# A change to a kernel

A Trainium2 kernel in raw Bass. Each change is traced through the code before it is run; then its result is given, and at the end why.

## The inputs

From the reference program:

~~~python
kernel_name = 'mk_adj_resnorm_d2_adj_r2_bc81e4'
_drawn_inputs = setup_inputs
def setup_inputs(seed: int=0):
    np.random.seed(seed)
    _w = jnp.asarray
    def _rec_inputs():
        import jax
        import jax.numpy as jnp
        _gk = jax.random.key(seed)
        x = -0.0005207 + 1.001 * jax.random.normal(jax.random.fold_in(_gk, 1), (8192, 128), jnp.float32)
        _a = jax.random.bernoulli(jax.random.fold_in(_gk, 2), 0.00195312, (8192, 8192))
        _a = jnp.logical_or(_a, jnp.swapaxes(_a, -1, -2))
        _a = jnp.logical_or(_a, jnp.eye(8192, dtype=bool))
        adj = _a.astype(jnp.int32)
        return (x, adj)
    x, adj = _rec_inputs()
    def _L0_gnn_setup():
        import jax, jax.numpy as jnp
        import numpy as np
        N = 4096
        D_IN = 128
        D_OUT = 128
        NEG_INF = -9000000000000000.0
        key = jax.random.key(seed)
        k1, k2, k3, k4 = jax.random.split(key, 4)
        node_features = jax.random.normal(k1, (N, D_IN), dtype=jnp.float32)
        adjacency_matrix = jax.random.randint(k2, (N, N), 0, 2, dtype=jnp.int32)
        W = jax.random.normal(k3, (D_OUT, D_IN), dtype=jnp.float32) / np.sqrt(D_IN)
        b_W = jnp.zeros((D_OUT,), dtype=jnp.float32)
        a_vec = jax.random.normal(k4, (2 * D_OUT,), dtype=jnp.float32) / np.sqrt(2 * D_OUT)
        b_a = jnp.zeros((1,), dtype=jnp.float32)
        return {'node_features': node_features, 'adjacency_matrix': adjacency_matrix, 'W': W, 'b_W': b_W, 'a_vec': a_vec, 'b_a': b_a}
    _L0_gnn_all = _L0_gnn_setup()
    _L0_gnn_in = {k: v for k, v in _L0_gnn_all.items() if k in ('W', 'b_W', 'a_vec', 'b_a')}
    del _L0_gnn_all
    def _L1_gnn_setup():
        import jax, jax.numpy as jnp
        import numpy as np
        N, IN_DIM, OUT_DIM = (4096, 128, 128)
        NEG_INF = -1000000000.0
        key = jax.random.key(seed)
        k1, k2, k3, k4 = jax.random.split(key, 4)
        X = jax.random.normal(k1, (N, IN_DIM), dtype=jnp.float32)
        A = jax.random.randint(k2, (N, N), 0, 2).astype(jnp.int32)
        W_fc = jax.random.normal(k3, (IN_DIM, OUT_DIM), dtype=jnp.float32) * (1.0 / np.sqrt(IN_DIM))
        b_fc = jnp.zeros((OUT_DIM,), dtype=jnp.float32)
        w_att = jax.random.normal(k4, (2 * OUT_DIM,), dtype=jnp.float32) * (1.0 / np.sqrt(2 * OUT_DIM))
        b_att = jnp.zeros((), dtype=jnp.float32)
        return {'X': X, 'A': A, 'W_fc': W_fc, 'b_fc': b_fc, 'w_att': w_att, 'b_att': b_att}
    _L1_gnn_all = _L1_gnn_setup()
    _L1_gnn_in = {k: v for k, v in _L1_gnn_all.items() if k in ('W_fc', 'b_fc', 'w_att', 'b_att')}
    del _L1_gnn_all
    return {'x': x, 'adj': adj, 'L0_gnn_W': _L0_gnn_in['W'], 'L0_gnn_b_W': _L0_gnn_in['b_W'], 'L0_gnn_a_vec': _L0_gnn_in['a_vec'], 'L0_gnn_b_a': _L0_gnn_in['b_a'], 'L1_gnn_W_fc': _L1_gnn_in['W_fc'], 'L1_gnn_b_fc': _L1_gnn_in['b_fc'], 'L1_gnn_w_att': _L1_gnn_in['w_att'], 'L1_gnn_b_att': _L1_gnn_in['b_att']}
def setup_inputs(seed=0):
    import zlib
    import numpy as np
    out = dict(_drawn_inputs(seed))
    spreads = {'L0_gnn_b_W': (0.0, 0.1), 'L1_gnn_b_fc': (0.0, 0.1)}
    factors = {}
    for name, (base, spread) in spreads.items():
        noise = np.random.default_rng([zlib.crc32(name.encode()), seed]).standard_normal(out[name].shape)
        drawn = base * np.exp(spread * noise) if base else spread * noise
        out[name] = jnp.asarray(drawn.astype(out[name].dtype))
    for name, factor in factors.items():
        out[name] = (out[name] * factor).astype(out[name].dtype)
    return out
~~~

## The kernel

This version passes the check below. Parts that the changes do not touch are left out, as marked.

~~~python
def build_two_layer_gat(nc, x, adj, w0, w0t, b0_col, b0, a12, ba, w1, b1, watt, packer, eye, out):
    import concourse.bass as bass
    from concourse import mybir
    from contextlib import ExitStack
    dt = mybir.dt
    F32, F16, F8 = dt.float32, dt.float16, dt.float8e4
    FLAG = dt.float8e3
    U8, U16, U32, I8, I32 = dt.uint8, dt.uint16, dt.uint32, dt.int8, dt.int32
    ALU, ACT, AX = mybir.AluOpType, mybir.ActivationFunctionType, mybir.AxisListType
    MAX = bass.bass_isa.ReduceOp.max
    ds = bass.ds
    P = 128
    N, D = x.shape
    TILES = N // P
    QUARTERS = 4
    CH = N // QUARTERS
    JQ = CH // P
    JH = TILES // 2
    QK = CH // (2 * P)
    WCOLS = CH // 2
    HALF = D + 1
    COLS = 2 * HALF
# ... lines 23 to 25 left out
    GJ = 8
    NG = TILES // GJ
    SLOPE = 0.2
    EPS = 1e-5
    LO = 2.0 ** 11
    TOP = 2.0 ** 25
    MASK = 0x4040
# ... lines 33 to 39 stand in the diff
    x_tiles = x.rearrange("(k p e) d -> e k p d", p=P, e=2)
    out_tiles = out.rearrange("(k p e) d -> e k p d", p=P, e=2)
    words_dram = nc.dram_tensor("words_dram", (TILES, P, WCOLS), U16, kind="Internal").ap()
    xh_dram = nc.dram_tensor("xh_dram", (TILES, P, 2 * D), F32, kind="Internal").ap()
    def row(dram, t):
        return dram[ds(t, 1)].rearrange("o p d -> p (o d)")
# ... lines 46 to 48 left out
    with ctx:
        def sb(name, shape, dtype):
            return ctx.enter_context(nc.sbuf_tensor(name, shape, dtype))
        def pb(name, shape, dtype):
            return ctx.enter_context(nc.psum_tensor(name, shape, dtype))
        def sem(name):
            return ctx.enter_context(nc.semaphore(name))
        s2_row = sb("s2_row", [P, N], F32)
        wts_pos = sb("wts_pos", [P, TILES, COLS], F16)
        wts_neg = sb("wts_neg", [P, TILES, COLS], F16)
        adj_in = sb("adj_in", [P, QUARTERS, CH], I32)
        h1_all = adj_in[:, :, :].rearrange("p q c -> p (q c)").bitcast(F32).rearrange("p (t d) -> p t d", d=D)
        present = sb("present", [P, QUARTERS, CH], U8)
        words_in = present[:, :, :].rearrange("p q c -> p (q c)").bitcast(U16).rearrange(
            "p (s w) -> p s w", w=WCOLS)
        edges = sb("edges", [P, QUARTERS, CH], U8)
        codes = sb("codes", [P, 2, CH], U8)
        words = sb("words", [P, 2, QK, P], U16)
# ... lines 67 to 71 left out
        scratch = sb("scratch", [P, 2, GJ * D], F32)
        xT_sb = scratch[:, :, :].rearrange("p a f -> p (a f)").rearrange("p (s f) -> p s f", f=XC)
        XBUFS = 4
        acc = sb("acc", [P, 2, 2 * COLS], F32)
        early = NG // 2
        under_masks = masks[:, 1].rearrange("p a k i -> p (a k i)").bitcast(F32)
        slots_pos = [scratch[:, n % 2, :] for n in range(NG)]
        low_wts = wts_pos[:, :, :].rearrange("p t c -> p (t c)").bitcast(F32)
        slots_neg = [under_masks[:, n * GJ * D:(n + 1) * GJ * D] for n in range(early)] + [
# ... lines 81 to 88 stand in the diff
        num = scratch[:, 0, 6 * D:6 * D + HALF]
        guarded = sb("guarded", [P, HALF], F32)
        pre = scratch[:, 0, 4 * D:6 * D].rearrange("p (b d) -> p b d", b=2)
        w0_sb = sb("w0_sb", [P, D], F32)
        h_rhs = sb("h_rhs", [P, D + 2], F32)
        b0_row = sb("b0_row", [P, D], F32)
        w1_sb = sb("w1_sb", [P, D], F32)
        eye_sb = sb("eye_sb", [P, P], F32)
        rep = sb("rep", [P, P], F32)
        x1T_sb = rep
        ones = w0_sb
        b1_row = sb("b1_row", [P, D], F32)
        wdst_row = sb("wdst_row", [P, D], F32)
        mean_row = sb("mean_row", [P, HALF], F32)
        hsum = h_rhs[:, 0:D]
        a12_sb = sb("a12_sb", [P, 2], F32)
        b0_sb = sb("b0_sb", [P, 1], F32)
        dn = sb("dn", [P, 2, TILES, 2], F16)
        ba_sb = sb("ba_sb", [P, 1], F32)
        s12 = sb("s12", [P, TILES, 2], F32)
        s_dst = sb("s_dst", [P, TILES], F32)
# ... lines 110 to 114 left out
        beta = sb("beta", [P, TILES], F32)
        v = sb("v", [P, 2, TILES], F32)
# ... lines 117 to 123 stand in the diff
        minus_half = sb("minus_half", [P, 1], F32)
        iszero = sb("iszero", [P, 1], F32)
        rden = sb("rden", [P, 2], F32)
# ... lines 127 to 129 left out
        rstd = sb("rstd", [P, 2], F32)
        psum = pb("psum", [P, 8, 512], F32)
# ... lines 132 to 137 stand in the diff
        const_in, eye_in, later_in = sem("const_in"), sem("eye_in"), sem("later_in")
        x_in_landed = [sem(f"x_in_landed{k}") for k in range(XSLOTS)]
        small_done, h_rhs_ready = sem("small_done"), sem("h_rhs_ready")
        xT_done, xT_copied = sem("xT_done"), sem("xT_copied")
        h_done, h_added, h_out = sem("h_done"), sem("h_added"), sem("h_out")
        s2_done, s2_copied = sem("s2_done"), sem("s2_copied")
        setup = sem("setup")
        hmax_in, hmax_out = sem("hmax_in"), sem("hmax_out")
        hsum_done, h_summed = sem("hsum_done"), sem("h_summed")
        bias_ready, rows_in, rows_out, exp_out = sem("bias_ready"), sem("rows_in"), sem("rows_out"), sem("exp_out")
        scaled, s12_made = sem("scaled"), sem("s12_made")
# ... lines 149 to 151 left out
        den_step = sem("den_step")
        adj_landed = [sem(f"adj_landed{q}") for q in range(QUARTERS)]
        present_made, signs_made, branch_made = sem("present_made"), sem("signs_made"), sem("branch_made")
        edges_low, edges_high = sem("edges_low"), sem("edges_high")
        pairs_made, codes_made = sem("pairs_made"), sem("codes_made")
        words_turned = [sem("words_turned0"), sem("words_turned1")]
        words_stored = [sem("words_stored0"), sem("words_stored1")]
        masks_made, acc_done, acc_copied = sem("masks_made"), sem("acc_done"), sem("acc_copied")
        x_res_landed = [sem("x_res_landed0"), sem("x_res_landed1")]
        fold, stats_made, veps_made, rstd_made = sem("fold"), sem("stats_made"), sem("veps_made"), sem("rstd_made")
        x1_made, x1T_done, x1T_copied, h1_done = sem("x1_made"), sem("x1T_done"), sem("x1T_copied"), sem("h1_done")
        h1_biased, h1_made, hsum_added = sem("h1_biased"), sem("h1_made"), sem("hsum_added")
# ... lines 164 to 171 stand in the diff
        fold1, stats1, veps1, rstd1, out_made = sem("fold1"), sem("stats1"), sem("veps1"), sem("rstd1"), sem("out_made")
        out_stored = [sem("out_stored0"), sem("out_stored1")]
        act_passed, dve_passed, pe_passed, sp_passed = sem("act_passed"), sem("dve_passed"), sem("pe_passed"), sem("sp_passed")
        block = ctx.enter_context(nc.Block())
        CONSTS = 6
        LATER = 3
        def product(engine, slot, vkind, g, src):
            return engine.tensor_tensor(
                slot.rearrange("p (j d) -> p j d", d=D), src[:, GJ * g:GJ * (g + 1), :],
                vK[:, vkind, GJ * g:GJ * (g + 1)].unsqueeze(2).to_broadcast([P, GJ, D]), ALU.mult)
        def denominator_columns(engine, wts, vkind, g):
            return engine.tensor_copy(wts[:, GJ * g:GJ * (g + 1), :].rearrange("p j (s c) -> p j s c", s=2)[:, :, :, D],
                                      dn[:, vkind, GJ * g:GJ * (g + 1), :])
        def high_half(wts, slot, g, scale):
            return nc.scalar.mul(wts[:, GJ * g:GJ * (g + 1), 0:D], slot.rearrange("p (j d) -> p j d", d=D), scale)
        def low_half(wts, vkind, slot, g):
            denominator_columns(nc.vector, wts, vkind, g)
# ... lines 189 to 201 stand in the diff
            return masks[:, 1 if isinstance(t, int) and t in (2, 3) else 0, b]
        @block.sync
        def _(sp):
            def load_x(c):
                if c >= XSLOTS:
                    sp.wait_ge(xT_done, c - XSLOTS + 1)
# ... lines 208 to 277 left out
            iteration(1)
            iteration(2)
            with sp.Fori(0, (TILES - 8) // 2) as u:
# ... lines 281 to 288 stand in the diff
                             xh_dram[GJ * g:GJ * (g + 1), :, D:2 * D].rearrange("t p d -> p t d")).then_inc(
                    h1_in[g], 16)
            def load_words(t, b, first=False):
                if not first:
                    sp.wait_ge(any_made, t - 1)
                sp.dma_start(words_in[:, b, :], row(words_dram, t)).then_inc(words_landed[b], 16)
            def load_x1(t, b, first=False):
                if first:
                    sp.wait_ge(fold, STEPS0 * (TILES - 1 + b))
                else:
                    sp.wait_ge(fold1, STEPS1 * (t - 1))
                sp.dma_start(x_res[:, b, :], xh_dram[ds(t, 1), :, 0:D].rearrange(
                    "o p d -> p (o d)")).then_inc(x1_landed[b], 16)
# ... lines 302 to 325 stand in the diff
                    load_words(t + 2, b)
                    load_x1(t, b)
                    store_out(b, u)
            for b in range(2):
                load_x1(TILES - 2 + b, b)
                store_out(b, JH - 2)
# ... lines 332 to 336 left out
        def _(act):
# ... lines 338 to 432 left out
            def iteration(n, u=0, last=False):
                copy_acc(n - 1, u)
                if n >= 3:
                    copy_x1T(n - 2, u)
                if not last:
                    make_present(0, n + 3, u)
                    make_present(1, n + 3, u)
                    make_signs(2, n + 3, u)
                    make_present(2, n + 3, u)
                    make_signs(3, n + 3, u)
                    make_present(3, n + 3, u)
                if n == 2:
                    copy_x1T(0)
            iteration(1)
            iteration(2)
# ... lines 448 to 483 stand in the diff
            nc.vector.memset(minus_half[:, :], -0.5)
            nc.vector.memset(eps[:, :], EPS)
            dve.wait_ge(small_done, 1)
            nc.vector.tensor_copy(h_rhs[:, D:D + 2], small_ps[:, 0:2]).then_inc(h_rhs_ready, 1)
            nc.vector.tensor_tensor(cst[:, 8:9], small_ps[:, 2:3], ba_sb[:, 0:1], ALU.add).then_inc(h_rhs_ready, 1)
# ... lines 489 to 554 left out
            def step(ins):
                steps[0] += 1
                ins.then_inc(setup, 1)
                dve.wait_ge(setup, steps[0])
# ... lines 559 to 572 left out
            def scales(layer_done):
                step(nc.vector.tensor_scalar(cst[:, 5:6], cst[:, 1:2], 1e-30, None, ALU.max))
                step(nc.vector.tensor_scalar(cst[:, 5:6].bitcast(I32), cst[:, 5:6].bitcast(I32), 0x7F800000,
                                             None, ALU.bitwise_and))
                step(nc.vector.reciprocal(cst[:, 6:7], cst[:, 5:6]))
                nc.vector.tensor_scalar(cst[:, 8:9], cst[:, 6:7], 1.0 / N, None, ALU.mult)
                step(nc.vector.tensor_scalar(cst[:, 7:8], cst[:, 6:7], TOP, None, ALU.mult))
            def scaled_v(kinds):
                if 1 in kinds:
                    nc.vector.tensor_scalar(vK[:, 1, :], v[:, 1, :], cst[:, 7:8], None, ALU.mult)
                else:
                    nc.vector.tensor_scalar(vK[:, 1, :], v[:, 0, :], cst[:, 7:8], 1.0 / LO, ALU.mult, ALU.mult)
                nc.vector.tensor_scalar(vK[:, 0, :], v[:, 0, :], cst[:, 7:8], None, ALU.mult).then_inc(scaled, 1)
            def scaled_denominators(kinds):
                for kind in kinds:
                    nc.vector.tensor_scalar(vD[:, kind, :], v[:, kind, :], TOP, None, ALU.mult).then_inc(den_step, 1)
                den_steps[0] += len(kinds)
                dve.wait_ge(den_step, den_steps[0])
            def denominators(kinds):
                for kind in kinds:
                    nc.vector.tensor_scalar(dn[:, kind, :, 0], vD[:, kind, :], 1.0 / LO, None, ALU.mult).then_inc(den_step, 1)
                dve.wait_ge(den_step, den_steps[0] + len(kinds))
                for kind in kinds:
                    nc.vector.scalar_tensor_tensor(dn[:, kind, :, 1], dn[:, kind, :, 0], -LO, vD[:, kind, :],
                                                   ALU.mult, ALU.add).then_inc(den_step, 1)
                den_steps[0] += 2 * len(kinds)
                dve.wait_ge(den_step, den_steps[0])
            def unpack(src, dst, odd):
                for q in range(QUARTERS):
                    left = 6 - 2 * q - odd
                    last = nc.vector.tensor_scalar(
                        dst[:, QK * q:QK * (q + 1)].rearrange("p k i -> p (k i)").bitcast(U16),
                        src.rearrange("p k i -> p (k i)"), abs(left), MASK,
                        ALU.logical_shift_left if left >= 0 else ALU.logical_shift_right, ALU.bitwise_and)
                return last
            def make_masks(n, u=0):
                t, b = 2 * u + n, n % 2
                dve.wait_ge(words_turned[b], 16 * (u + n // 2 + 1))
                if n >= 2:
                    dve.wait_ge(acc_done, t - 1)
                unpack(words[:, b], masks[:, b, 1], 0)
                unpack(words[:, b], masks[:, b, 0], 1).then_inc(masks_made, 1)
            den_steps = [0]
# ... lines 616 to 640 stand in the diff
                chained(nc.vector.bn_stats(bn[:, :], pre[:, b, :]))
                dve.sem_inc(dve_passed, 1)
                nc.vector.bn_aggr(mv[:, b, :], bn[:, :]).then_inc(stats, 1)
            def normalise(t, b, ready, made, stored, nth):
# ... lines 645 to 647 left out
                nc.vector.tensor_scalar(xh[:, b, 0:D], pre[:, b, :], mv[:, b, 0:1], rstd[:, b:b + 1],
                                        ALU.subtract, ALU.mult).then_inc(made, 1)
            def finish_h1(n, u=0):
                t, b = 2 * u + n, n % 2
                dve.wait_ge(h1_done, t + 1)
                if n:
# ... lines 654 to 663 stand in the diff
                    dve.wait_ge(lo_pos, n - 1)
                product(nc.vector, slots_pos[n], 0, g, h_all).then_inc(y_pos, 1)
                if n in neg_on_dve:
                    if n >= early + 2:
                        dve.wait_ge(lo_neg, n - 1)
                    product(nc.vector, slots_neg[n], 1, g, h_all).then_inc(y_neg_dve, 1)
# ... lines 670 to 674 left out
            for n in range(NG):
# ... lines 676 to 688 left out
                if n in (2, 4, 7):
                    make_edges_low((2, 4, 7).index(n) + 1)
                if n == 5:
                    dve.wait_ge(lo_neg, early)
                    make_masks(1)
                dve.wait_ge(hi_pos, n + 1)
# ... lines 695 to 719 stand in the diff
                    finish_h1(0)
            iteration(1)
            iteration(2)
# ... lines 723 to 775 stand in the diff
            with dve.Fori(0, (TILES - 4) // 2) as u:
                for k in range(2):
                    iteration1(2 * u + k + 3, 1 - k, u + 2, 16 * u + 48)
            iteration1(TILES - 1, 1, JH, None, last=True)
            iteration1(TILES, 0, JH, None, last=True)
        @block.gpsimd
        def _(pool):
            pool.wait_ge(hmax_in, CHUNKS + 1)
            nc.gpsimd.partition_all_reduce(cst[:, 0:2], cst[:, 0:2], P, MAX).then_inc(hmax_out, 1)
            def inverse_std(t, b, made, veps_s, done):
                pool.wait_ge(made, t + 1)
                nc.gpsimd.tensor_tensor(veps[:, :], mv[:, b, 1:2], eps[:, :], ALU.add).then_inc(veps_s, 1)
                pool.wait_ge(veps_s, t + 1)
                nc.gpsimd.tensor_tensor(rstd[:, b:b + 1], veps[:, :], minus_half[:, :], ALU.pow).then_inc(done, 1)
            def add_h(t, b):
                pool.wait_ge(h1_made, t + 1)
                nc.gpsimd.tensor_tensor(hsum[:, :], hsum[:, :], xh[:, b, D:2 * D], ALU.add).then_inc(hsum_added, 1)
# ... lines 793 to 798 stand in the diff
                    inverse_std(t, 1 - k, stats_made, veps_made, rstd_made)
                    add_h(t - 1, k)
# ... lines 801 to 822 stand in the diff
        @block.tensor
        def _(pe):
# ... lines 825 to 867 left out
            def multiply(t, b, jobs=()):
# ... lines 869 to 871 left out
                for j in range(TILES):
                    n, j = j, TILES - 1 - j
                    for kind, wts in ((1, wts_neg), (0, wts_pos)):
                        last = nc.tensor.matmul(acc_ps[b][kind][:, 0:COLS], stationary(masks[:, b, kind], j),
# ... lines 876 to 879 left out
                last.then_inc(acc_done, 1)
            def transpose_x1(t, b):
                pe.wait_ge(x1_made, t + 1)
                nc.tensor.transpose(x1T_ps[:, 0:P], xh[:, b, 0:D], eye_sb[:, :]).then_inc(x1T_done, 1)
            def make_h1(t, older=True):
                pe.wait_ge(x1T_copied, t + 1)
# ... lines 886 to 899 stand in the diff
            pe.wait_ge(h_rhs_ready, 4)
            for j in range(TILES - 1, -1, -1):
                last = nc.tensor.matmul(mean_ps[:, 0:D], ones[:, :], h_all[:, j, :], start=(j == TILES - 1),
                                        stop=(j == 0))
                if j % GJ == 0:
# ... lines 905 to 907 left out
            def share(t, n):
                for j in range(TILES - 1 - GJ * n, TILES - 1 - GJ * (n + 1), -1):
                    for kind, wts in ((1, wts_neg), (0, wts_pos)):
                        last = nc.tensor.matmul(acc_ps[t][kind][:, 0:COLS], stationary(masks[:, t, kind], j),
# ... lines 912 to 915 left out
            for n in range(NG):
                pe.wait_ge(lo_pos, n + 1)
                pe.wait_ge(lo_neg, n + 1)
                done = share(0, n)
                if n == NG - 1:
                    done.then_inc(acc_done, 1)
                if n == late:
                    pe.wait_ge(masks_made, 2)
                    for m in range(late):
                        share(1, m)
# ... lines 926 to 962 stand in the diff
                    multiply1(2 * u + b, b)
def kernel(x, adj, L0_gnn_W, L0_gnn_b_W, L0_gnn_a_vec, L0_gnn_b_a, L1_gnn_W_fc, L1_gnn_b_fc, L1_gnn_w_att,
# ... lines 965 to 982 left out
    ins = [nc.dram_tensor(name, a.shape, mybir.dt.from_np(a.dtype), kind="ExternalInput").ap()
# ... lines 984 to 987 left out
~~~

## The check

Each version is built for the chip and then run in the instruction-level simulator with its race detector on. The run must end, and the outputs must be finite and agree with the reference within bounds. A version can fail by a data race, a semaphore race, a deadlock, NaN or inf, wrong values, a read of memory that it has not written, or a refusal by the build. The simulator fills memory that was never written with NaN and refuses most reads of bytes that still belong to an earlier tile.

## Change 1, to the kernel above

~~~diff
--- before.py
+++ after.py
@@ -33,7 +33,7 @@
     NEG_BYTE = 31
     POS_BITS = 0x20202020
     STEPS0 = 8
-    STEPS1 = 7
+    STEPS1 = 8
     adj_v = adj.rearrange("(k p e) (q c) -> e k p q c", p=P, e=2, q=QUARTERS)
     x_chunks = x.rearrange("(c k p e) d -> c p k (e d)", k=XT // 2, p=P, e=2)
     XSLOTS = 4
@@ -81,8 +81,14 @@
             (low_wts[:, 0:GJ * D], acc[:, :, :].rearrange("p b c -> p (b c)")[:, 0:GJ * D])[n % 2]
             for n in range(early, NG)]
         neg_on_dve = (0, 3, 6)
-        slots1 = [wts_neg[:, :, :].rearrange("p t c -> p (t c)").bitcast(F32)[:, g * GJ * D:(g + 1) * GJ * D]
-                  for g in range(NG)]
+        FIRST = NG - 1
+        TA = GJ * FIRST
+        wts_first = s2_row[:, :].bitcast(F16)[:, 0:TA * COLS].rearrange("p (t c) -> p t c", c=COLS)
+        flat_edges = edges[:, :, :].rearrange("p q c -> p (q c)").bitcast(F32)
+        flat_present = present[:, :, :].rearrange("p q c -> p (q c)").bitcast(F32)
+        slots1 = (flat_edges[:, 0:GJ * D], flat_edges[:, GJ * D:2 * GJ * D], flat_present[:, GJ * D:2 * GJ * D],
+                  codes[:, :, :].rearrange("p b c -> p (b c)").bitcast(F32))
+        y1_on_dve = (0, 1)
         x_res = sb("x_res", [P, 2, D], F32)
         xh = scratch[:, 0, 0:4 * D].rearrange("p (b d) -> p b d", b=2)
         total = scratch[:, 1, 0:COLS]
@@ -117,7 +123,9 @@
         vK = sb("vK", [P, 2, TILES], F32)
         vD = guarded[:, 0:2 * TILES].rearrange("p (k t) -> p k t", k=2)
         chunk_max = sb("chunk_max", [P, CHUNKS], F32)
-        hmax_t = sb("hmax_t", [P, TILES], F32)
+        top = sb("top", [P, 4], F32)
+        k1 = sb("k1", [P, 8], F32)
+        scale_first = sb("scale_first", [P, 1], F32)
         cst = sb("cst", [P, 10], F32)
         sig_bias = sb("sig_bias", [P, 1], F32)
         eps = sb("eps", [P, 1], F32)
@@ -132,6 +140,8 @@
         bank = [psum[:, i, :] for i in range(8)]
         acc_ps = [(bank[0], bank[1]), (bank[2], bank[3])]
         x1T_ps, h1_ps = bank[6], bank[7]
+        top_ps, square_ps = bank[5][:, 0:P], bank[4]
+        acc1_ps = [(bank[0], bank[1]), (bank[2], bank[3]), (bank[4], bank[5])]
         xT_ps, s2_ps, small_ps, mean_ps = bank[0:2], bank[6:8], bank[7], bank[5]
         def h_ps(b):
             return psum[:, 2 + 2 * b:4 + 2 * b, 0:2 * (D + 2)].rearrange("p n (k c) -> p n k c", c=D + 2)
@@ -164,8 +174,9 @@
         xh_stored = [sem("xh_stored0"), sem("xh_stored1")]
         h1_in = [sem(f"h1_in{g}") for g in range(NG)]
         max1_in, max1_out = sem("max1_in"), sem("max1_out")
-        y1, hi1, lo1 = sem("y1"), sem("hi1"), sem("lo1")
-        y1_pool, left1, lo1_pool = sem("y1_pool"), sem("left1"), sem("lo1_pool")
+        y1_dve, y1_act, hi1, lo1 = sem("y1_dve"), sem("y1_act"), sem("hi1"), sem("lo1")
+        shifted, scale_made = sem("shifted"), sem("scale_made")
+        squared, squares_summed, k1_in, k1_out = sem("squared"), sem("squares_summed"), sem("k1_in"), sem("k1_out")
         words_landed = [sem("words_landed0"), sem("words_landed1")]
         any_made, masks1_made, acc1_done, acc1_copied = sem("any_made"), sem("masks1_made"), sem("acc1_done"), sem("acc1_copied")
         x1_landed = [sem("x1_landed0"), sem("x1_landed1")]
@@ -189,13 +200,6 @@
             return nc.vector.scalar_tensor_tensor(
                 wts[:, GJ * g:GJ * (g + 1), HALF:HALF + D], wts[:, GJ * g:GJ * (g + 1), 0:D], -LO,
                 slot.rearrange("p (j d) -> p j d", d=D), ALU.mult, ALU.add)
-        def left_over(wts, slot, g):
-            blocks = slot.rearrange("p (j d) -> p j d", d=D)
-            return nc.gpsimd.tensor_tensor(blocks, blocks, wts[:, GJ * g:GJ * (g + 1), 0:D], ALU.subtract)
-        def low_from_left_over(wts, slot, g):
-            return nc.scalar.mul(wts[:, GJ * g:GJ * (g + 1), HALF:HALF + D], slot.rearrange("p (j d) -> p j d", d=D), LO)
-        pool_groups = [g for g in range(NG) if g % 3 == 2 or g == NG - 1]
-        dve_groups = [g for g in range(NG) if g not in pool_groups]
         def stationary(mask, j):
             return mask[:, j // 2, :].rearrange("p (i e) -> p i e", e=2)[:, :, j % 2].bitcast(F8)
         def mask1(t, b):
@@ -281,8 +285,8 @@
                 for k in range(2):
                     iteration(k + 3, u)
             iteration(TILES - 5)
-            for t in range(TILES - 4, TILES):
-                iteration(t, fed=False, turned=t + 2 < TILES, stored=t + 1 < TILES)
+            for t in range(TILES - 4, TILES - 2):
+                iteration(t, fed=False)
             sp.wait_ge(present_made, 4 * TILES)
             def load_h1(g):
                 sp.dma_start(h1_all[:, GJ * g:GJ * (g + 1), :],
@@ -302,24 +306,26 @@
             def store_out(b, u):
                 sp.wait_ge(out_made, 2 * u + b + 1)
                 sp.dma_start(node_rows(out_tiles, b, u), xh[:, b, 0:D]).then_inc(out_stored[b], 16)
-            for b in range(2):
-                sp.wait_ge(words_stored[b], 16 * JH)
+            for g in range(FIRST):
+                load_h1(g)
+            iteration(TILES - 2, fed=False, turned=False)
             sp.wait_ge(edges_high, TILES)
             for t in range(2):
+                sp.wait_ge(words_stored[t], 16 * JH)
                 load_words(t, t, first=True)
-            sp.wait_ge(xh_stored[0], 16 * (JH - 1))
-            sp.wait_ge(xh_stored[1], 16 * (JH - 1))
-            for g in range(NG - 1):
-                load_h1(g)
+            iteration(TILES - 1, fed=False, turned=False, stored=False)
+            for b in range(2):
+                sp.wait_ge(xh_stored[b], 16 * (JH - 1))
+            sp.dma_start(h1_all[:, TA:TILES - 2, :],
+                         xh_dram[TA:TILES - 2, :, D:2 * D].rearrange("t p d -> p t d")).then_inc(h1_in[FIRST], 16)
+            load_x1(0, 0, first=True)
+            load_words(2, 0)
+            load_words(3, 1)
             for t in range(TILES - 2, TILES):
                 store_xh(t)
             for b in range(2):
                 sp.wait_ge(xh_stored[b], 16 * JH)
-            load_h1(NG - 1)
-            for t in range(2):
-                load_x1(t, t, first=True)
-            for t in (0, 1):
-                load_words(t + 2, t)
+            load_x1(1, 1, first=True)
             with sp.Fori(0, (TILES - 4) // 2) as u:
                 for b in range(2):
                     t = 2 * u + b + 2
@@ -448,36 +454,59 @@
             with act.Fori(0, (TILES - 6) // 2) as u:
                 for k in range(2):
                     iteration(k + 3, u)
-            for t in range(TILES - 3, TILES):
-                iteration(t, last=True)
+            def high_first(g):
+                if g == 0:
+                    act.wait_ge(branch_made, TILES)
+                if g in y1_on_dve:
+                    act.wait_ge(y1_dve, g + 1)
+                else:
+                    act.wait_ge(h1_in[g], 16)
+                    if g >= len(slots1):
+                        act.wait_ge(lo1, g - len(slots1) + 1)
+                    slot = slots1[g % len(slots1)].rearrange("p (j d) -> p j d", d=D)
+                    for j in range(GJ):
+                        last = nc.scalar.mul(slot[:, j, :], h1_all[:, GJ * g + j, :],
+                                             vK[:, 0, GJ * g + j:GJ * g + j + 1])
+                    last.then_inc(y1_act, 1)
+                    act.wait_ge(y1_act, g - len(y1_on_dve) + 1)
+                high_half(wts_first, slots1[g % len(slots1)], g, 1.0 / LO).then_inc(hi1, 1)
+            iteration(TILES - 3, last=True)
+            act.wait_ge(shifted, 1)
+            nc.scalar.activation(v[:, 0, 0:TA], s_dst[:, 0:TA], ACT.Exp, bias=top[:, 1:2]).then_inc(exp_out, 1)
+            for g in y1_on_dve:
+                high_first(g)
+            act.wait_ge(scaled, 2)
+            act.wait_ge(words_turned[1], 16 * JH)
+            high_first(2)
+            iteration(TILES - 2, last=True)
+            high_first(3)
+            high_first(4)
+            iteration(TILES - 1, last=True)
+            high_first(5)
             copy_x1T(TILES - 2)
+            high_first(6)
             copy_acc(TILES - 1)
             copy_x1T(TILES - 1)
-            act.wait_ge(max1_out, 3)
-            nc.scalar.activation(v[:, 0, :], s_dst[:, :], ACT.Exp, bias=cst[:, 3:4]).then_inc(exp_out, 1)
-            def lo_half1(g):
-                act.wait_ge(left1, pool_groups.index(g) + 1)
-                low_from_left_over(wts_pos, slots1[g], g).then_inc(lo1_pool, 1)
-            for g in range(NG):
-                if g in pool_groups:
-                    act.wait_ge(y1_pool, pool_groups.index(g) + 1)
-                    high_half(wts_pos, slots1[g], g, 1.0).then_inc(hi1, 1)
-                else:
-                    act.wait_ge(y1, dve_groups.index(g) + 1)
-                    high_half(wts_pos, slots1[g], g, 1.0 / LO).then_inc(hi1, 1)
-                if g - 1 in pool_groups:
-                    lo_half1(g - 1)
-            lo_half1(NG - 1)
-            def copy_acc1(t, b, older=True):
+            act.wait_ge(shifted, 2)
+            nc.scalar.activation(v[:, 0, TA:TILES], s_dst[:, TA:TILES], ACT.Exp, bias=top[:, 3:4]).then_inc(exp_out, 1)
+            nc.scalar.activation(scale_first[:, :], top[:, 0:1], ACT.Exp, bias=top[:, 3:4]).then_inc(scale_made, 1)
+            act.wait_ge(y1_dve, len(y1_on_dve) + 1)
+            high_half(wts_neg, slots1[0], FIRST, 1.0 / LO).then_inc(hi1, 1)
+            def copy_acc1(n, u=0):
+                t, b = 2 * u + n, n % 2
                 act.wait_ge(acc1_done, t + 1)
-                if older:
+                if n == 0:
+                    act.wait_ge(scale_made, 1)
+                if n >= 2:
                     act.wait_ge(fold1, STEPS1 * (t - 2) + 1)
-                nc.scalar.copy(acc[:, b, 0:COLS], acc_ps[b][0][:, 0:COLS]).then_inc(acc1_copied, 1)
-            copy_acc1(0, 0, older=False)
-            copy_acc1(1, 1, older=False)
-            with act.Fori(1, JH) as u:
-                for b in range(2):
-                    copy_acc1(2 * u + b, b)
+                first, rest = acc1_ps[2 if n == 2 else b]
+                nc.scalar.mul(acc[:, b, 0:COLS], first[:, 0:COLS], scale_first[:, 0:1])
+                nc.scalar.copy(acc[:, b, COLS:2 * COLS], rest[:, 0:COLS]).then_inc(acc1_copied, 1)
+            for t in range(4):
+                copy_acc1(t)
+            with act.Fori(0, (TILES - 4) // 2) as u:
+                for k in range(2):
+                    copy_acc1(k + 4, u)
         @block.vector
         def _(dve):
             nc.vector.memset(sig_bias[:, :], -32.0)
@@ -616,25 +645,23 @@
             scales(0)
             dve.wait_ge(exp_out, 1)
             scaled_v((0, 1))
-            def fold_tile(done, t, b, two_branches, copied, landed, nth, stats):
+            def fold_tile(done, t, b, descale, copied, landed, nth, stats):
                 n = [0]
-                count = STEPS0 if two_branches else STEPS1
+                count = STEPS0
                 def chained(ins):
                     n[0] += 1
                     ins.then_inc(done, 1)
                     dve.wait_ge(done, count * t + n[0])
                 dve.wait_ge(copied, t + 1)
-                src = acc[:, b, 0:COLS]
-                if two_branches:
-                    chained(nc.vector.tensor_tensor(total[:, :], acc[:, b, 0:COLS], acc[:, b, COLS:2 * COLS], ALU.add))
-                    src = total[:, :]
+                chained(nc.vector.tensor_tensor(total[:, :], acc[:, b, 0:COLS], acc[:, b, COLS:2 * COLS], ALU.add))
+                src = total[:, :]
                 chained(nc.vector.scalar_tensor_tensor(num[:, :], src[:, HALF:COLS], 1.0 / LO, src[:, 0:HALF],
                                                        ALU.mult, ALU.add))
                 chained(nc.vector.tensor_scalar(iszero[:, :], num[:, D:HALF], 0.0, None, ALU.is_equal))
                 chained(nc.vector.scalar_tensor_tensor(guarded[:, :], mean_row[:, :], iszero[:, 0:1], num[:, :],
                                                        ALU.mult, ALU.add))
                 chained(nc.vector.reciprocal(rden[:, 0:1], guarded[:, D:HALF]))
-                chained(nc.vector.tensor_scalar(rden[:, 1:2], rden[:, 0:1], cst[:, 5:6], None, ALU.mult))
+                chained(nc.vector.tensor_scalar(rden[:, 1:2], rden[:, 0:1], descale, None, ALU.mult))
                 dve.wait_ge(landed, nth)
                 chained(nc.vector.scalar_tensor_tensor(pre[:, b, :], guarded[:, 0:D], rden[:, 1:2], x_res[:, b, :],
                                                        ALU.mult, ALU.add))
@@ -654,10 +681,10 @@
                     dve.wait_ge(hsum_added, t)
                 nc.vector.tensor_tensor(xh[:, b, D:2 * D], h1_ps[:, 0:D], b1_row[:, :], ALU.add).then_inc(h1_biased, 1)
                 dve.wait_ge(h1_biased, t + 1)
+                if n >= TILES - 2:
+                    nc.vector.tensor_tensor(h1_all[:, n, :], h1_ps[:, 0:D], b1_row[:, :], ALU.add)
                 nc.vector.scalar_tensor_tensor(num[:, 0:D], xh[:, b, D:2 * D], 1.0, wdst_row[:, :], ALU.mult,
-                                               ALU.mult, accum_out=s_dst[:, ds(t, 1)])
-                nc.vector.tensor_reduce(hmax_t[:, ds(t, 1)], xh[:, b, D:2 * D], AX.X, ALU.max,
-                                        apply_absolute_value=True).then_inc(h1_made, 1)
+                                               ALU.mult, accum_out=s_dst[:, ds(t, 1)]).then_inc(h1_made, 1)
             def products(n):
                 g = NG - 1 - n
                 if n >= 2:
@@ -695,25 +722,82 @@
                 low_half(wts_pos, 0, slots_pos[n], g).then_inc(lo_pos, 1)
                 dve.wait_ge(hi_neg, n + 1)
                 low_half(wts_neg, 1, slots_neg[n], g).then_inc(lo_neg, 1)
+            dve.wait_ge(later_in, 16 * LATER)
+            nc.vector.tensor_tensor(b0_row[:, :], w1_sb[:, :], w1_sb[:, :], ALU.mult).then_inc(squared, 1)
             dve.wait_ge(hsum_done, 1)
             nc.vector.memset(mean_row[:, D:HALF], 1.0)
             step(nc.vector.tensor_scalar(mean_row[:, 0:D], mean_ps[:, 0:D], cst[:, 8:9], None, ALU.mult))
-            def iteration(n, u=0, masked=True, coded=True, branched=True):
+            def bound_features():
+                dve.wait_ge(squares_summed, 1)
+                step(nc.vector.tensor_reduce(k1[:, 4:5], square_ps[:, 0:D], AX.X, ALU.max))
+                nc.vector.tensor_scalar(k1[:, 4:5], k1[:, 4:5], float(D), 1e-30, ALU.mult, ALU.max).then_inc(k1_in, 1)
+                nc.vector.tensor_reduce(k1[:, 6:7], b1_row[:, :], AX.X, ALU.max, apply_absolute_value=True)
+            def scale_features():
+                dve.wait_ge(k1_out, 1)
+                step(nc.vector.scalar_tensor_tensor(k1[:, 7:8], k1[:, 5:6], k1[:, 4:5], k1[:, 6:7], ALU.mult, ALU.add))
+                step(nc.vector.tensor_scalar(k1[:, 0:1].bitcast(I32), k1[:, 7:8].bitcast(I32), 0x7F800000,
+                                             None, ALU.bitwise_and))
+                step(nc.vector.reciprocal(k1[:, 1:2], k1[:, 0:1]))
+                nc.vector.tensor_scalar(k1[:, 3:4], k1[:, 1:2], 1.0 / N, None, ALU.mult)
+                step(nc.vector.tensor_scalar(k1[:, 2:3], k1[:, 1:2], TOP, None, ALU.mult))
+            def largest(nth, last):
+                dve.wait_ge(h1_made, last)
+                nc.vector.tensor_reduce(top[:, 2:3], s_dst[:, 0:last], AX.X, ALU.max).then_inc(max1_in, 1)
+            def shift(nth):
+                dve.wait_ge(max1_out, nth)
+                at = 2 * nth - 2
+                step(nc.vector.tensor_reduce(top[:, at:at + 1], top_ps, AX.X, ALU.max))
+                nc.vector.tensor_scalar(top[:, at + 1:at + 2], top[:, at:at + 1], -1.0, None, ALU.mult).then_inc(
+                    shifted, 1)
+            def scaled_v1(first, last):
+                nc.vector.tensor_scalar(vK[:, 0, first:last], v[:, 0, first:last], k1[:, 2:3], None, ALU.mult).then_inc(
+                    scaled, 1)
+            def denominators1(first, last):
+                step(nc.vector.tensor_scalar(vD[:, 0, first:last], v[:, 0, first:last], TOP, None, ALU.mult))
+                step(nc.vector.tensor_scalar(dn[:, 0, first:last, 0], vD[:, 0, first:last], 1.0 / LO, None, ALU.mult))
+                step(nc.vector.scalar_tensor_tensor(dn[:, 0, first:last, 1], dn[:, 0, first:last, 0], -LO,
+                                                    vD[:, 0, first:last], ALU.mult, ALU.add))
+            def product1(g):
+                dve.wait_ge(h1_in[g], 16)
+                product(nc.vector, slots1[0 if g == FIRST else g], 0, g, h1_all).then_inc(y1_dve, 1)
+            def low1(g):
+                dve.wait_ge(hi1, g + 1)
+                low_half(wts_neg if g == FIRST else wts_first, 0, slots1[0 if g == FIRST else g % len(slots1)],
+                         g).then_inc(lo1, 1)
+            def join_words1(t, b, nth):
+                dve.wait_ge(words_landed[b], nth)
+                flat = words[:, b].rearrange("p k i -> p (k i)")
+                nc.vector.scalar_tensor_tensor(flat, words_in[:, b, :], 1, words_in[:, b, :],
+                                               ALU.logical_shift_right, ALU.bitwise_or).then_inc(any_made, 1)
+            def unpack1(t, b, older=False):
+                dve.wait_ge(any_made, t + 1)
+                if older:
+                    dve.wait_ge(acc1_done, t - 1)
+                unpack(words[:, b], mask1(t, b), 0).then_inc(masks1_made, 1)
+            def iteration(n, u=0, masked=True, coded=True, branched=True, beside=(), after=()):
                 t = 2 * u + n
                 if masked:
                     make_masks(n + 1, u)
+                if n == 2:
+                    bound_features()
                 if coded:
                     make_edges_high(n + 2, u)
                     make_codes(n + 2, u)
-                fold_tile(fold, t - 1, 1 - n % 2, True, acc_copied, x_res_landed[(n - 1) % 2],
+                fold_tile(fold, t - 1, 1 - n % 2, cst[:, 5:6], acc_copied, x_res_landed[(n - 1) % 2],
                           16 * (u + (n - 1) // 2 + 1), stats_made)
+                for job in after:
+                    job()
                 if branched:
                     make_branch(n + 3, u)
                 if n >= 2:
                     if n >= 3:
                         finish_h1(n - 2, u)
+                for job in beside:
+                    job()
                 normalise(t - 1, 1 - n % 2, rstd_made, x1_made, xh_stored[(n - 1) % 2],
                           16 * (u + (n - 1) // 2) if n >= 3 else None)
+                if n == 2:
+                    scale_features()
                 if branched:
                     make_edges_low(n + 3, u)
                 if n == 2:
@@ -723,53 +807,48 @@
             with dve.Fori(0, (TILES - 6) // 2) as u:
                 for k in range(2):
                     iteration(k + 3, u)
-            iteration(TILES - 3, branched=False)
-            iteration(TILES - 2, coded=False, branched=False)
-            iteration(TILES - 1, masked=False, coded=False, branched=False)
+            iteration(TILES - 3, branched=False, after=(lambda: largest(1, TA),))
+            shift(1)
+            dve.wait_ge(signs_made, 2 * TILES)
+            dve.wait_ge(exp_out, 2)
+            scaled_v1(0, TA)
+            dve.wait_ge(scaled, 2)
+            product1(0)
+            product1(1)
+            denominators1(0, TA)
+            low1(0)
+            iteration(TILES - 2, coded=False, branched=False, after=(lambda: low1(1), lambda: low1(2)))
+            dve.wait_ge(acc_done, TILES - 1)
+            def masks1_first(t):
+                join_words1(t, t, 16)
+                unpack1(t, t)
+            iteration(TILES - 1, masked=False, coded=False, branched=False,
+                      after=(lambda: masks1_first(0),), beside=(lambda: low1(3),))
+            masks1_first(1)
+            low1(4)
             finish_h1(TILES - 2)
-            def make_masks1(t, b, older=True, nth=None):
-                dve.wait_ge(words_landed[b], nth)
-                flat = words[:, b].rearrange("p k i -> p (k i)")
-                nc.vector.scalar_tensor_tensor(flat, words_in[:, b, :], 1, words_in[:, b, :],
-                                               ALU.logical_shift_right, ALU.bitwise_or).then_inc(any_made, 1)
-                dve.wait_ge(any_made, t + 1)
-                if older:
-                    dve.wait_ge(acc1_done, t - 1)
-                elif t < 2:
-                    dve.wait_ge(acc_done, TILES - 1)
-                unpack(words[:, b], mask1(t, b), 0).then_inc(masks1_made, 1)
-            make_masks1(0, 0, older=False, nth=16)
-            make_masks1(1, 1, older=False, nth=16)
-            fold_tile(fold, TILES - 1, 1, True, acc_copied, x_res_landed[1], 16 * JH, stats_made)
+            low1(5)
+            low1(6)
+            fold_tile(fold, TILES - 1, 1, cst[:, 5:6], acc_copied, x_res_landed[1], 16 * JH, stats_made)
+            join_words1(2, 0, 32)
             normalise(TILES - 1, 1, rstd_made, x1_made, xh_stored[1], 16 * (JH - 1))
+            unpack1(2, 0)
             finish_h1(TILES - 1)
-            dve.wait_ge(h1_made, TILES)
-            nc.vector.tensor_reduce(cst[:, 0:1], s_dst[:, :], AX.X, ALU.max)
-            nc.vector.tensor_reduce(cst[:, 1:2], hmax_t[:, :], AX.X, ALU.max).then_inc(max1_in, 1)
-            dve.wait_ge(max1_out, 1)
-            nc.vector.tensor_scalar(cst[:, 3:4], cst[:, 0:1], -1.0, None, ALU.mult).then_inc(max1_out, 2)
-            scales(1)
-            dve.wait_ge(exp_out, 2)
-            scaled_v((0,))
-            scaled_denominators((0,))
-            dve.wait_ge(scaled, 2)
-            def low1(g):
-                dve.wait_ge(hi1, g + 1)
-                low_half(wts_pos, 0, slots1[g], g).then_inc(lo1, 1)
-            for n, g in enumerate(dve_groups):
-                dve.wait_ge(h1_in[g], 16)
-                product(nc.vector, slots1[g], 0, g, h1_all).then_inc(y1, 1)
-                if n == 0:
-                    denominators((0,))
-                if n:
-                    low1(dve_groups[n - 1])
-            low1(dve_groups[-1])
+            largest(2, TILES)
+            shift(2)
+            dve.wait_ge(exp_out, 3)
+            scaled_v1(TA, TILES)
+            dve.wait_ge(scaled, 3)
+            product1(FIRST)
+            denominators1(TA, TILES)
+            low1(FIRST)
             dve.wait_ge(hsum_done, 2)
-            nc.vector.tensor_scalar(mean_row[:, 0:D], h1_ps[:, 0:D], cst[:, 8:9], None, ALU.mult)
+            nc.vector.tensor_scalar(mean_row[:, 0:D], h1_ps[:, 0:D], k1[:, 3:4], None, ALU.mult)
             def iteration1(t, b, nth, nth_w, last=False, older=True):
-                if not last:
-                    make_masks1(t + 1, 1 - b, older=not isinstance(t, int) or t > 2, nth=nth_w)
-                fold_tile(fold1, t - 1, 1 - b, False, acc1_copied, x1_landed[1 - b], 16 * nth, stats1)
+                if not last and (not isinstance(t, int) or t > 1):
+                    join_words1(t + 1, 1 - b, nth_w)
+                    unpack1(t + 1, 1 - b, older=not isinstance(t, int) or t > 2)
+                fold_tile(fold1, t - 1, 1 - b, k1[:, 0:1], acc1_copied, x1_landed[1 - b], 16 * nth, stats1)
                 normalise(t - 1, 1 - b, rstd1, out_made, out_stored[1 - b], 16 * (nth - 1) if older else None)
             iteration1(1, 1, 1, 32, older=False)
             iteration1(2, 0, 1, 32, older=False)
@@ -793,6 +872,8 @@
             pool.wait_ge(hsum_done, 1)
             nc.gpsimd.memset(hsum[:, :], 0.0)
             inverse_std(0, 0, stats_made, veps_made, rstd_made)
+            pool.wait_ge(k1_in, 1)
+            nc.gpsimd.tensor_tensor(k1[:, 5:6], k1[:, 4:5], minus_half[:, :], ALU.pow).then_inc(k1_out, 1)
             with pool.Fori(0, (TILES - 2) // 2) as u:
                 for k in range(2):
                     t = 2 * u + k + 1
@@ -801,22 +882,6 @@
             inverse_std(TILES - 1, 1, stats_made, veps_made, rstd_made)
             add_h(TILES - 2, 0)
             add_h(TILES - 1, 1)
-            pool.wait_ge(max1_in, 1)
-            nc.gpsimd.partition_all_reduce(cst[:, 0:2], cst[:, 0:2], P, MAX).then_inc(max1_out, 1)
-            pool.wait_ge(den_step, 7)
-            def subtract1(n):
-                g = pool_groups[n]
-                pool.wait_ge(hi1, g + 1)
-                denominator_columns(nc.gpsimd, wts_pos, 0, g)
-                left_over(wts_pos, slots1[g], g).then_inc(left1, 1)
-            for n, g in enumerate(pool_groups):
-                pool.wait_ge(h1_in[g], 16)
-                product(nc.gpsimd, slots1[g], 1, g, h1_all).then_inc(y1_pool, 1)
-                if n == 1:
-                    pool.wait_ge(den_step, 9)
-                if n:
-                    subtract1(n - 1)
-            subtract1(len(pool_groups) - 1)
             with pool.Fori(0, JH) as u:
                 for b in range(2):
                     inverse_std(2 * u + b, b, stats1, veps1, rstd1)
@@ -886,14 +951,19 @@
                 if older:
                     pe.wait_ge(h1_made, t)
                 nc.tensor.matmul(h1_ps[:, 0:D], x1T_sb[:, :], w1_sb[:, :], start=True, stop=True).then_inc(h1_done, 1)
+            def turn_top(nth):
+                pe.wait_ge(max1_in, nth)
+                nc.tensor.transpose(top_ps, top[:, 2:3].to_broadcast([P, P]), eye_sb[:, :]).then_inc(max1_out, 1)
             def iteration(n, u=0):
                 t, b = 2 * u + n, n % 2
                 jobs = []
                 if n >= 2:
                     at = (44, 56) if n == 2 else (6, 24)
                     jobs += [(at[0], lambda: transpose_x1(t - 2, b)), (at[1], lambda: make_h1(t - 2, older=n > 2))]
+                if n == TILES - 3:
+                    jobs.append((46, lambda: turn_top(1)))
                 if n == TILES - 1:
-                    jobs += [(48, lambda: transpose_x1(t - 1, 1 - b)), (60, lambda: make_h1(t - 1))]
+                    jobs += [(46, lambda: transpose_x1(t - 1, 1 - b)), (56, lambda: make_h1(t - 1))]
                 multiply(t, b, jobs)
             pe.wait_ge(later_in, 16 * LATER)
             pe.wait_ge(h_out, CHUNKS)
@@ -926,37 +996,47 @@
                 if n >= late:
                     done = share(1, n)
             done.then_inc(acc_done, 1)
+            pe.wait_ge(squared, 1)
+            nc.tensor.matmul(square_ps[:, 0:D], ones[:, :], b0_row[:, :], start=True, stop=True).then_inc(squares_summed, 1)
             iteration(2)
-            with pe.Fori(0, (TILES - 4) // 2) as u:
+            with pe.Fori(0, (TILES - 6) // 2) as u:
                 for k in range(2):
                     iteration(k + 3, u)
+            iteration(TILES - 3)
+            iteration(TILES - 2)
             iteration(TILES - 1)
-            transpose_x1(TILES - 1, 1)
-            make_h1(TILES - 1)
-            pe.wait_ge(hsum_added, TILES)
-            pe.wait_ge(h1_made, TILES)
-            nc.tensor.matmul(h1_ps[:, 0:D], ones[:, :], hsum[:, :], start=True, stop=True).then_inc(hsum_done, 1)
-            pe.wait_ge(masks1_made, 2)
-            for g in range(NG):
-                if g in pool_groups:
-                    pe.wait_ge(lo1_pool, pool_groups.index(g) + 1)
-                else:
-                    pe.wait_ge(lo1, dve_groups.index(g) + 1)
-                for b in range(2):
-                    for j in range(GJ * g, GJ * (g + 1)):
-                        done = nc.tensor.matmul(acc_ps[b][0][:, 0:COLS], stationary(mask1(b, b), j),
-                                                wts_pos[:, j, :], start=(j == 0), stop=(j == TILES - 1))
-                    if g == NG - 1:
-                        done.then_inc(acc1_done, 1)
+            def add_mean():
+                pe.wait_ge(hsum_added, TILES)
+                pe.wait_ge(h1_made, TILES)
+                nc.tensor.matmul(h1_ps[:, 0:D], ones[:, :], hsum[:, :], start=True, stop=True).then_inc(hsum_done, 1)
+            def group1(to, mask, wts, g, first, last):
+                for j in range(GJ * g, GJ * (g + 1)):
+                    done = nc.tensor.matmul(to[:, 0:COLS], stationary(mask, j), wts[:, j, :],
+                                            start=(j == GJ * first), stop=(j == GJ * last + GJ - 1))
+                return done
+            between = {(0, 6): lambda: transpose_x1(TILES - 1, 1), (1, 1): lambda: make_h1(TILES - 1),
+                       (1, 3): lambda: turn_top(2), (2, 3): add_mean}
+            for t in range(3):
+                pe.wait_ge(masks1_made, t + 1)
+                if t < 2:
+                    pe.wait_ge(acc_copied, TILES - 1 + t)
+                for g in range(FIRST):
+                    if (t, g) in between:
+                        between[t, g]()
+                    if t == 0:
+                        pe.wait_ge(lo1, g + 1)
+                    group1(acc1_ps[t][0], mask1(t, t % 2), wts_first, g, 0, FIRST - 1)
+            pe.wait_ge(lo1, NG)
+            for t in range(3):
+                group1(acc1_ps[t][1], mask1(t, t % 2), wts_neg, FIRST, FIRST, FIRST).then_inc(acc1_done, 1)
             def multiply1(t, b):
                 pe.wait_ge(masks1_made, t + 1)
                 pe.wait_ge(acc1_copied, t - 1)
                 pe.sem_inc(pe_passed, 1)
-                for j in range(TILES):
-                    last = nc.tensor.matmul(acc_ps[b][0][:, 0:COLS], stationary(mask1(t, b), j),
-                                            wts_pos[:, j, :], start=(j == 0), stop=(j == TILES - 1))
-                last.then_inc(acc1_done, 1)
-            multiply1(2, 0)
+                for g in range(NG):
+                    done = group1(acc1_ps[b][g // FIRST], mask1(t, b), wts_neg if g == FIRST else wts_first, g,
+                                  FIRST if g == FIRST else 0, FIRST if g == FIRST else FIRST - 1)
+                done.then_inc(acc1_done, 1)
             multiply1(3, 1)
             with pe.Fori(2, JH) as u:
                 for b in range(2):
~~~

### Trace

1. Hunks in order.
- STEPS1 becomes 8.
- `wts_first` aliases `s2_row`. `slots1` has four entries in `edges`, `present` and `codes`.
- `hmax_t` goes; `top`, `k1` and `scale_first` come.
- `top_ps` is bank 5, `square_ps` bank 4, and `acc1_ps` adds banks 4 and 5 as a third pair.
- Semaphores are swapped; the GpSimd weight helpers go.
- SP: groups 0..6 of h1 load earlier, h1 group 7 is a partial load, and `load_x1(0, 0)` moves before the last `store_xh`.
- ScalarE: `high_first`, two exps, `scale_first`, a scaled `copy_acc1`.
- VectorE: always a two-part fold, feature bounds, two shifts, interleaved layer-1 preparation.
- GpSimd: one pow, no subtraction work.
- TensorE: `turn_top`, the squares matmul, three first tiles in split groups.

2. Sizes. TILES=64, GJ=8, NG=8, FIRST=7, TA=56, COLS=258. `wts_first` needs 56*258=14448 F16; `s2_row` holds 16384. Each slot is 1024 F32 = 4096 bytes: slots 0 and 1 fill `edges` (8192 bytes), slot 2 is bytes 4096..8191 of `present`, slot 3 is all 4096 bytes of `codes`. `words_in[:, 0:2]` is bytes 0..4095 of `present`, disjoint from slot 2. SBUF use shrinks: 256 bytes leave, 52 arrive.

3. Fold count: total, num, iszero, guarded, reciprocal, rden, pre and bn_stats are 8 steps. `copy_acc1` waits for `STEPS1 * (t - 2) + 1`, the total step of tile t-2, which is the only reader of acc. This agrees.

4. Arithmetic. `shift(1)` leaves m1 and -m1 in top[0], top[1]; `shift(2)` leaves m2 and -m2 in top[2], top[3]. `scale_first` is exp(m1-m2), applied to the first 56 tiles' sums, and the rest is added. `k1[7]` is sqrt(D*max column square)+max|b1|, a Cauchy bound on h1. `TOP/k1[0]` gives at most 2^26, and after 1/LO 2^15, within F16. Descaling by `k1[0]` and the mean by `1/(N*k1[0])` match. `k1[6]` has no semaphore of its own, but the chained waits in `fold_tile` are on later VectorE instructions and lie before `scale_features`.

5. Does the late TensorE order deadlock? At (0,6) `transpose_x1(63)` waits for x1_made 64. VectorE reaches that after `low1(6)`, which needs hi1 7. ScalarE's `high_first(6)` needs `copy_x1T(62)`, whose transpose is job 46 of TensorE iteration 63. That needs `normalise(62)`, after `low1(3)` (hi1 4), which ScalarE issues after its iteration 62. Then `copy_acc(63)`, fold 63, and the transpose proceeds. (1,1) comes before `finish_h1(63)`, and (1,3) and (2,3) follow `finish_h1(63)` and `largest(2)`; no cycle.

6. Could `masks1_first(0)` block on words while SP waits for h1? The flags `turned` and `stored` formerly were `t+2 < TILES` and `t+1 < TILES`, so they concern words. The SP iteration body is left out; the count of 31 stores per slot before `store_xh(62)` implies iteration t stores xh(t-2). SP iteration 62 then needs `finish_h1(60)`, in VectorE iteration 62. The words of tiles 0 and 1 are loaded next. No cycle appears.

7. Masks and banks. Masks 0 and 1 lie in `masks[:, 0]`, written after acc_done 63; mask 2 in `masks[:, 1, 0]`, written after fold 63, hence after acc_copied 64. Bank 0 is rewritten after acc_copied 63, bank 2 after 64. Bank 5 takes `top_ps`, read in `shift(2)`, before the wait `lo1, NG`. Tile 3 waits for acc1_copied 2, tile 4 for 3. All ordered.

8. The early h1 loads lost their `xh_stored` wait. They read tiles 0..55. `normalise(58)` and `normalise(59)` on VectorE waited for 16*29 on each slot, so tiles 0..57 had landed. By step 6's count, SP iteration 61 stores tile 59 after its h1_made, later than both. Group 7 waits for 31 stores per slot and reads 56..61; 62 and 63 are written straight into `h1_all`, with `h1_made` 64 awaited before `product1(FIRST)`.

9. Now the moved `load_x1(0, 0, first=True)`. Formerly both first x1 loads followed `sp.wait_ge(xh_stored[b], 16 * JH)`, so x1_landed also meant that the stores of xh(62) and xh(63) had read their slots. Now the SP order is: x1 load 0, words 2, words 3, `store_xh(62)`, `store_xh(63)`, the wait for 16*32, then x1 load 1. What orders the store's read of `xh[:, 0]` against layer 1's first write there? That write is in `iteration1(1, 1, 1, 32, older=False)`: `normalise(0, 0, rstd1, out_made, out_stored[0], None)` writes `xh[:, 0, 0:D]`, with no store to await.

10. Candidate closers, each in turn.
- Fold 0 waits for acc1_copied 1, from ScalarE after acc1_done and scale_made; neither depends on SP's late stores.
- x1_landed[0] at 16 comes from the DMA issued before the store.
- h1_in[7], words_landed[0] at 32 and words_landed[1] at 32 come from DMAs issued earlier too.
- hsum_done 2 follows GpSimd's adds and h1_made 64, and rstd1 follows stats1.
- The only awaiters of xh_stored[0] at 16*32 are on SP, and what follows is x1 load 1, consumed in `iteration1(2, ...)`, after `normalise(0)` on VectorE.

Queue position does not help: the Trainium skill (DMA: Bandwidth & Descriptors) says DMAs are ordered only by awaiting the completion semaphore. Three lines of `normalise` are left out, but the call passes None for the count. The store reads xh[:, 0, 0:256] as an xh row, whose x1 half is the overwritten range.

11. Slot 1 is safe: `normalise(1)` follows x1_landed[1], which follows both stores. `x_res[:, 0]` is safe under `fold >= 8*63`. The words buffers follow words_stored at 16*32.

12. Weighing: arithmetic, banks and progress hold. The unordered pair is xh tile 62's DMA read and VectorE's layer-1 tile 0 write in `xh[:, 0, 0:D]`. In time the store probably ends well before, so values would come out right, but no wait carries that order, and a detector that follows semaphores should report it. A data race is forecast; the remaining doubt is the omitted lines and whether the detector sees a pair far apart in time.

Verdict before the run: it fails with a data race (chance of passing: 24 in 100).

### Result

The version failed with a data race.

~~~text
RaceCondition: Single-core race (core 0)
WRITE(scratch) without proper synchronization with prior op READ(scratch) that updates xh_stored0 to 512, but this WRITE only waited on xh_stored0 >= 496. The prior op is SDMA packets on HWDGE queue of SP (qSPDynamicHW) engines 0,1,2,3,4,5,6,7,8,9,10,11,12,13,14,15 (#545 on engine 0).
Prior Instruction I-404 :  SP DMACopy wait:S[h1_made]>=63 out=[dt.float32@xh_dram_set+2031616:[[256, 128], [1, 256]]] in=[dt.float32@scratch_set:[[2048, 128], [1, 256]]] queue=qSPDynamicHW mode=Copy oob_is_err=True cce_op=AluOpType.bypass single_packet=False ant_dge_precooked=True  update:S[xh_stored0]+=16
Current Instruction I-1904 : DVE TensorScalarPtr wait:S[rstd1]>=1 out=[dt.float32@scratch_set:[[2048, 128], [1, 128]]] in=[dt.float32@scratch_set+512:[[2048, 128], [1, 128]], dt.float32@mv_set:[[4, 128], [1, 1]], dt.float32@rstd_set:[[2, 128], [1, 1]]] op0=AluOpType.subtract reverse0=False op1=AluOpType.mult reverse1=False apply_transpose=False is_tensor_scalar_addr=False is_scalar_tensor_tensor=False is_tensor_tensor_scan=False negate_second_output=False  update:S[out_made]++1
~~~

## Trying a fix

Steps 9, 10 and 12 found it: I-404 is the xh tile 62 store that raises xh_stored0 to 512, and I-1904 is `normalise(0)` of layer 1, whose VectorE order knows only 496. VectorE must await `xh_stored[0]` at `16 * JH` before that first write.

~~~diff
--- before.py
+++ after.py
@@ -851,4 +851,5 @@
                 fold_tile(fold1, t - 1, 1 - b, k1[:, 0:1], acc1_copied, x1_landed[1 - b], 16 * nth, stats1)
                 normalise(t - 1, 1 - b, rstd1, out_made, out_stored[1 - b], 16 * (nth - 1) if older else None)
+            dve.wait_ge(xh_stored[0], 16 * JH)
             iteration1(1, 1, 1, 32, older=False)
             iteration1(2, 0, 1, 32, older=False)
~~~

The wait covers all 32 stores of slot 0, so layer 1's write follows the read of tile 62. SP issues that store after fold 504, any_made 2 and h1_made 63, all signalled before the new wait, so no cycle arises. Slot 1 is already covered by x1 load 1. The early loads and bank reuse recount as ordered. What remains is a later fault or wrong values that the stopped run never reached. Chance of passing: 85 in 100.

The patched version passed the check.

The pass confirms that slot 0's last store was the missing order and that no later fault or wrong values stood behind it in the simulator; the patched version was not run on a chip. The patch cures the fault and keeps the early load of x1 tile 0. Standing before `fold_tile` rather than before the write itself, the wait gives up the overlap of that store with layer 1's first fold.

## Why change 1 failed

The rule is that a compute engine may overwrite a buffer which a DMA reads only when the write is ordered after that DMA's completion, as it is, directly or through other waits, after a wait for its full completion count. It comes from the message and from the Trainium skill's DMA page. In the earlier kernel both first x1 loads followed `sp.wait_ge(xh_stored[b], 16 * JH)`, so `x1_landed` carried that order to VectorE before its first layer-1 write.

On a chip the pair is equally unordered, and a late store would write layer-1 output as tile 62's x1. The remaining layer-1 setup stands between them, so actual harm is unclear (not run).

The trace in hindsight. Steps 9 and 10 decided it: the moved load, the None count, and the search through each semaphore that could have closed the gap. Step 6 inferred from left-out lines that iteration t stores xh(t-2), and step 8 relied on it; the pass of the patched version supports the early h1 loads. Step 10 left three lines of `normalise` unseen, and step 12 doubted that the detector would see a pair far apart in time. The report settles both.

To carry over. When a DMA load is moved ahead of a completion wait, list what its landing semaphore used to prove to other engines, and check the first overwrite of every buffer that the later stores still read.
